# Start-up reordering of the fused two-layer GNN kernel: split first adjacency loads, half of the support computation moved into the main loop, parameter loads moved to another queue

A Trainium2 kernel in raw Bass, reviewed for correctness before it was run.

## The reference

~~~python
import numpy as np
import jax
import jax.numpy as jnp
def _softmax(x, axis=-1):
    return jax.nn.softmax(x, axis=axis)
def _gelu(x):
    return jax.nn.gelu(x, approximate=True)
def _silu(x):
    return jax.nn.silu(x)
def _sigmoid(x):
    return jax.nn.sigmoid(x)
def _layernorm(x, axis=-1, eps=1e-05):
    m = jnp.mean(x, axis=axis, keepdims=True)
    v = jnp.var(x, axis=axis, keepdims=True)
    return (x - m) / jnp.sqrt(v + eps)
def _scatter_add(tgt, idx, src, axis=0):
    return tgt.at[idx].add(src)
def _segment_sum(src, seg, n):
    return jax.ops.segment_sum(src, seg, n)
kernel_name = 'mk_adj_resnorm_d2_adj_r2_de5e19'
def setup_inputs(seed: int=0):
    np.random.seed(seed)
    _w = jnp.asarray
    def _rec_inputs():
        import jax
        import jax.numpy as jnp
        _gk = jax.random.key(seed)
        x = -9.806e-05 + 1 * jax.random.normal(jax.random.fold_in(_gk, 1), (2048, 64), jnp.float32)
        _a = jax.random.bernoulli(jax.random.fold_in(_gk, 2), 0.000976562, (2048, 2048))
        _af = _a.astype(jnp.float32)
        adj = _af
        return (x, adj)
    x, adj = _rec_inputs()
    def _L0_gnn_setup():
        import jax, jax.numpy as jnp
        import numpy as np
        N, D_IN, D_OUT = (4096, 64, 64)
        MAX_NEIGH = 100
        DECAY = 0.5
        key = jax.random.key(seed)
        k1, k2, k3, k4 = jax.random.split(key, 4)
        stdv = 1.0 / np.sqrt(D_OUT)
        inputs = {'input': jax.random.normal(k1, (N, D_IN), dtype=jnp.float32), 'adj': jax.random.randint(k2, (N, N), 0, 2).astype(jnp.float32), 'weight': jax.random.uniform(k3, (D_IN, D_OUT), minval=-stdv, maxval=stdv, dtype=jnp.float32), 'bias': jax.random.uniform(k4, (D_OUT,), minval=-stdv, maxval=stdv, dtype=jnp.float32)}
        return inputs
    _L0_gnn_all = _L0_gnn_setup()
    _L0_gnn_in = {k: v for k, v in _L0_gnn_all.items() if k in ('weight', 'bias')}
    del _L0_gnn_all
    def _L1_gnn_setup():
        import jax, jax.numpy as jnp
        import numpy as np
        N, D_IN, D_OUT = (8192, 64, 64)
        AVG_DEG = 32.0
        L2_EPS = 1e-12
        key = jax.random.key(seed)
        kx, ka, kw, kb = jax.random.split(key, 4)
        X = jax.random.normal(kx, (N, D_IN), dtype=jnp.float32)
        adj = (jax.random.uniform(ka, (N, N)) < AVG_DEG / N).astype(jnp.float32)
        bound = 1.0 / np.sqrt(2 * D_IN)
        W = jax.random.uniform(kw, (2 * D_IN, D_OUT), dtype=jnp.float32, minval=-bound, maxval=bound)
        b = jax.random.uniform(kb, (D_OUT,), dtype=jnp.float32, minval=-bound, maxval=bound)
        return {'X': X, 'adj': adj, 'W': W, 'b': b}
    _L1_gnn_all = _L1_gnn_setup()
    _L1_gnn_in = {k: v for k, v in _L1_gnn_all.items() if k in ('W', 'b')}
    del _L1_gnn_all
    return {'x': x, 'adj': adj, 'L0_gnn_weight': _L0_gnn_in['weight'], 'L0_gnn_bias': _L0_gnn_in['bias'], 'L1_gnn_W': _L1_gnn_in['W'], 'L1_gnn_b': _L1_gnn_in['b']}
def reference(x, adj, L0_gnn_weight, L0_gnn_bias, L1_gnn_W, L1_gnn_b):
    import jax
    import jax.numpy as jnp
    def _L0_gnn_ref(input, adj, weight, bias):
        import jax, jax.numpy as jnp
        import numpy as np
        N, D_IN, D_OUT = (4096, 64, 64)
        MAX_NEIGH = 100
        DECAY = 0.5
        support = input @ weight
        mask = (adj != 0).astype(support.dtype)
        rank = jnp.cumsum(mask, axis=1)
        deg = rank[:, -1:]
        k = jnp.minimum(deg, float(MAX_NEIGH))
        pos = rank - (deg - k)
        w = mask * jnp.where(pos > 0, DECAY ** (k - pos), 0.0)
        out = w @ support + bias
        return out
    def _L1_gnn_ref(X, adj, W, b):
        import jax, jax.numpy as jnp
        import numpy as np
        N, D_IN, D_OUT = (8192, 64, 64)
        AVG_DEG = 32.0
        L2_EPS = 1e-12
        deg = jnp.clip(jnp.sum(adj, axis=1, keepdims=True) + 1.0, 1.0, None)
        h_neigh = (adj @ X + X) / deg
        concat = jnp.concatenate([X, h_neigh], axis=1)
        z = concat @ W + b
        out = jax.nn.relu(z)
        norm = jnp.linalg.norm(out, axis=1, keepdims=True)
        return out / jnp.maximum(norm, L2_EPS)
    x = _layernorm(x + _L0_gnn_ref(x, adj, L0_gnn_weight, L0_gnn_bias), axis=-1)
    x = _layernorm(x + _L1_gnn_ref(x, adj, L1_gnn_W, L1_gnn_b), axis=-1)
    return x
_drawn_inputs = setup_inputs
def setup_inputs(seed=0):
    import zlib
    import numpy as np
    out = dict(_drawn_inputs(seed))
    spreads = {}
    factors = {'L1_gnn_b': 3.942}
    for name, (base, spread) in spreads.items():
        noise = np.random.default_rng([zlib.crc32(name.encode()), seed]).standard_normal(out[name].shape)
        drawn = base * np.exp(spread * noise) if base else spread * noise
        out[name] = jnp.asarray(drawn.astype(out[name].dtype))
    for name, factor in factors.items():
        out[name] = (out[name] * factor).astype(out[name].dtype)
    return out
~~~

## The kernel before

This version passed the check below.

~~~python
from contextlib import ExitStack
import concourse.bass as bass
from concourse import mybir
P = 128
N, D = 2048, 64
NB = N // P
PARTS = 3
PD = PARTS * D
CH = 512
RT = CH // P
PAIRS = N // (2 * CH)
QB = 4
UNITS = 2 * NB // QB
RING = 8
WRING = 4
LAG = 3
PT = 2 * RT
SECOND = NB
FINISH = SECOND + LAG + 1
TS = 256
NEIGH = 100
EXP1 = 128
LN_EPS = 1e-5
SS_MIN = 1e-24
SUP_SCALE = 2.0 ** (127 - NEIGH)
LAYER1 = [(0, 0), (0, 1), (1, 0), (0, 2), (0, 3), (1, 1), (0, 4), (1, 2), (0, 5), (1, 3), (1, 4), (1, 5)]
LAST = 1
ALU = mybir.AluOpType
ACT = mybir.ActivationFunctionType
AX_X = mybir.AxisListType.X
F32 = mybir.dt.float32
BF16 = mybir.dt.bfloat16
I16 = mybir.dt.int16
def build(nc, x, adj, w0, b0, w1, b1, out):
    with ExitStack() as ctx:
        def sb(name, shape, dt):
            return ctx.enter_context(nc.sbuf_tensor(name, shape, dt))
        def psum(name, shape, dt):
            return ctx.enter_context(nc.psum_tensor(name, shape, dt))
        def sem(name):
            return ctx.enter_context(nc.semaphore(name))
        stage = sb("stage", [P, RING, RT, QB * P], F32)
        adjT = sb("adjT", [P, NB, N], BF16)
        wts = sb("wts", [P, 2, WRING, CH], BF16)
        xs = sb("xs", [P, NB, D], F32)
        xb = sb("xb", [P, NB, D], F32)
        xT = sb("xT", [P, NB // 2, P], F32)
        sup32 = sb("sup32", [P, NB, D], F32)
        left32 = sb("left32", [P, NB, D], F32)
        sup = sb("sup", [P, NB, PD], BF16)
        x1 = sb("x1", [P, NB, D], F32)
        x1T = sb("x1T", [P, PT // 2, P], F32)
        yu = sb("yu", [P, NB, 2, D], F32)
        ysp = sb("ysp", [P, NB, PD + 2], BF16)
        suffix = sb("suffix", [P, P], BF16)
        rest = sb("rest", [P, P], BF16)
        ident16 = sb("ident16", [P, P], BF16)
        ident32 = sb("ident32", [P, P], F32)
        wd0 = sb("wd0", [P, 2, D], F32)
        wd1 = sb("wd1", [P, 2, 2, D], F32)
        b0row = sb("b0row", [P, D], F32)
        b1row = sb("b1row", [P, D], F32)
        t0 = sb("t0", [P, 2 * PT, D], F32)
        t1 = sb("t1", [P, 2 * PT, D], F32)
        t2 = sb("t2", [P, 2 * PT, D], F32)
        var = sb("var", [P, 2, 2 * PT], F32)
        root = sb("root", [P, 2, 2 * PT], F32)
        small = sb("small", [P, 4, 2 * PT], F32)
        outs = sb("outs", [P, NB, D], F32)
        acc = psum("acc", [P, PT, TS], F32)
        tmp = psum("tmp", [P, 2, CH], F32)
        cnt = psum("cnt", [P, 2, CH], F32)
        agg = [cnt[:, :, :].rearrange("p b (h n) -> p (b h) n", h=2), acc[:, 0:RT, :], acc[:, RT:PT, :],
               tmp[:, :, :].rearrange("p b (h n) -> p (b h) n", h=2)]
        x_loaded = [sem(f"x_loaded{h}") for h in range(2)]
        w0_loaded = sem("w0_loaded")
        par_loaded = sem("par_loaded")
        adj_loaded = [sem(f"adj_loaded{i}") for i in range(RING)]
        wd_zeroed = sem("wd_zeroed")
        zeroed = sem("zeroed")
        ident32_ready = sem("ident32_ready")
        consts = sem("consts")
        xT_done = sem("xT_done")
        xT_ready = sem("xT_ready")
        sup_done = sem("sup_done")
        sup_steps = sem("sup_steps")
        sup_left = sem("sup_left")
        biased = sem("biased")
        scaled = sem("scaled")
        added = sem("added")
        squared = sem("squared")
        normed = sem("normed")
        summed = sem("summed")
        centred = sem("centred")
        spreads = sem("spreads")
        sup_ready = sem("sup_ready")
        tmp_full = sem("tmp_full")
        tmp_read = sem("tmp_read")
        cnt_done = [sem(f"cnt_done{i}") for i in range(2)]
        w_ready = [sem(f"w_ready{i}") for i in range(2)]
        w_used = [sem(f"w_used{i}") for i in range(2)]
        acc_read = sem("acc_read")
        x1_ready = sem("x1_ready")
        y_ready = sem("y_ready")
        diag_ready = sem("diag_ready")
        agg_done = sem("agg_done")
        chain = sem("chain")
        to_root = sem("to_root")
        rooted = sem("rooted")
        out_ready = sem("out_ready")
        stored = sem("stored")
        groups = [(p, NB // 2 - 1 - k, c) for p in range(PAIRS) for k in range(NB // 2) for c in range(2)]
        fills = []
        for i, g in enumerate(groups):
            if i == FINISH + 5:
                fills += [("x1T", 0)]
            if i == FINISH + 6:
                fills += [("yu", 0, 0), ("yu", 0, 1)]
            fills.append(("adj", g))
        fills += [("x1T", 1), ("yu", 1, 0), ("yu", 1, 1)]
        number = {f: i for i, f in enumerate(fills)}
        def unit(p, bp, c):
            return p * UNITS + (NB // QB - 1 - bp // 2) * 2 + c
        def nth(p, b):
            return p * NB + NB - 1 - b
        x_v = x.rearrange("(t p) d -> p t d", p=P)
        out_v = out.rearrange("(t p) d -> p t d", p=P)
        adj_v = adj.rearrange("(c r p) (q n) -> c q p r n", r=RT, p=P, n=QB * P)
        block = ctx.enter_context(nc.Block())
        @block.sync
        def _(sp):
            for h in (1, 0):
                sp.dma_start(xs[:, h * PT:(h + 1) * PT, :], x_v[:, h * PT:(h + 1) * PT, :]).then_inc(x_loaded[h], 16)
            for p in range(PAIRS):
                for q in range(NB // QB):
                    for c in range(2):
                        u = p * UNITS + 2 * q + c
                        if u >= RING:
                            v = u - RING
                            old = (v // UNITS, 2 * (NB // QB - 1 - v % UNITS // 2), v % 2)
                            sp.wait_ge(tmp_full, number[("adj", old)] + 1)
                        sp.dma_start(stage[:, u % RING, :, :],
                                     adj_v[2 * p + c, NB // QB - 1 - q]).then_inc(adj_loaded[u % RING], 16)
            for g in range(2):
                sp.wait_ge(out_ready, g + 1)
                sp.dma_start(out_v[:, g * PT:(g + 1) * PT, :],
                             outs[:, g * PT:(g + 1) * PT, :]).then_inc(stored, 16)
            sp.wait_ge(stored, 32)
        @block.gpsimd
        def _(pool):
            nc.gpsimd.memset(ident32[:], 0.0).then_inc(zeroed, 1)
            nc.gpsimd.memset(ident16[:], 0.0).then_inc(zeroed, 1)
            nc.gpsimd.memset(suffix[:], -float(EXP1)).then_inc(zeroed, 1)
            nc.gpsimd.memset(rest[:], -float(EXP1)).then_inc(zeroed, 1)
            def select(t, op, fill, s=1):
                return nc.gpsimd.affine_select(out=t[:, :], in_=t[:, :], compare_op=op, fill=fill, base=0,
                                               pattern=[[-s, P]], channel_multiplier=s)
            pool.wait_ge(zeroed, 4)
            select(ident32, ALU.not_equal, 1.0).then_inc(ident32_ready, 1)
            select(ident16, ALU.not_equal, 1.0).then_inc(consts, 1)
            pool.wait_ge(consts, 1)
            select(suffix, ALU.is_ge, 0.0).then_inc(consts, 1)
            select(rest, ALU.is_ge, 0.0, -1).then_inc(consts, 1)
            pool.wait_ge(consts, 3)
            select(suffix, ALU.not_equal, float(EXP1 * NEIGH)).then_inc(consts, 1)
            select(rest, ALU.not_equal, -float(EXP1 * (NEIGH + 1))).then_inc(consts, 1)
            nc.gpsimd.memset(ysp[:, :, PD:PD + 2], 1.0).then_inc(consts, 1)
            for p in range(PAIRS):
                for c in range(2):
                    pool.wait_ge(cnt_done[c], (p + 1) * NB)
                for b in range(p * PT, (p + 1) * PT):
                    d = adjT[:, b, b * P:(b + 1) * P]
                    nc.gpsimd.tensor_tensor(d, d, ident16[:, :], ALU.add).then_inc(diag_ready, 1)
                pool.wait_ge(tmp_read, number[("yu", p, 1)] + 1)
                u = yu[:, p * PT:(p + 1) * PT, 1, :]
                nc.gpsimd.tensor_tensor(u, u, b1row[:, :].unsqueeze(1).to_broadcast([P, PT, D]),
                                        ALU.add).then_inc(biased, 1)
            pool.wait_ge(biased, PAIRS)
            for g, step in LAYER1:
                v = slice(PT * g, PT * g + PT)
                if step == 0:
                    pool.wait_ge(scaled, g + 1)
                    nc.gpsimd.tensor_tensor(t0[:, v, :], t0[:, v, :], yu[:, v, 1, :], ALU.add).then_inc(added, 1)
                if step == 2 and g < LAST:
                    pool.wait_ge(normed, g + 1)
                    nc.gpsimd.tensor_tensor(t0[:, v, :], t0[:, v, :], x1[:, v, :], ALU.add).then_inc(summed, 1)
        @block.scalar
        def _(act):
            act.wait_ge(wd_zeroed, 2)
            for h in range(2):
                act.dma_start(wd0[h * D:(h + 1) * D, h, :], w0).then_inc(w0_loaded, 16)
            act.dma_start(b0row[:, :], b0.partition_broadcast(P)).then_inc(par_loaded, 16)
            act.dma_start(b1row[:, :], b1.partition_broadcast(P)).then_inc(par_loaded, 16)
            for h in range(2):
                act.dma_start(wd1[h * D:(h + 1) * D, h, 0, :], w1[D:2 * D, :]).then_inc(par_loaded, 16)
                act.dma_start(wd1[h * D:(h + 1) * D, h, 1, :], w1[0:D, :]).then_inc(par_loaded, 16)
            for k, h in enumerate((1, 0)):
                act.wait_ge(xT_done, k + 1)
                nc.scalar.copy(xT[:, 4 * h:4 * h + 4, :],
                               acc[:, 2 * h:2 * h + 2, :].rearrange("p a (b n) -> p (a b) n", n=P)).then_inc(xT_ready, 1)
            for k, h in enumerate((1, 0)):
                v = slice(h * PT, (h + 1) * PT)
                act.wait_ge(sup_done, k + 1)
                nc.scalar.activation(sup32[:, v, :], acc[:, 4 + 2 * h:6 + 2 * h, :].rearrange("p a (b d) -> p (a b) d", d=D),
                                     ACT.Copy, scale=SUP_SCALE).then_inc(sup_steps, 1)
                act.wait_ge(sup_steps, 3 * k + 1)
                nc.scalar.copy(sup[:, v, 0:D], sup32[:, v, :]).then_inc(sup_steps, 1)
                act.wait_ge(sup_left, k + 1)
                nc.scalar.copy(sup[:, v, D:2 * D], left32[:, v, :]).then_inc(sup_steps, 1)
            def take_root(n, k, v):
                act.wait_ge(to_root, n + 1)
                nc.scalar.activation(root[:, k, v], var[:, k, v], ACT.Sqrt).then_inc(rooted, 1)
            for p in range(PAIRS):
                for b in reversed(range(NB)):
                    for c in range(2):
                        n = nth(p, b)
                        act.wait_ge(cnt_done[c], n + 1)
                        if n >= WRING:
                            act.wait_ge(w_used[c], n - WRING + 1)
                        nc.scalar.activation(wts[:, c, b % WRING, :].bitcast(I16), cnt[:, c, :],
                                             ACT.Relu).then_inc(w_ready[c], 1)
                    if p == 1 and b == NB - 3 - LAG:
                        take_root(0, 0, slice(0, PT))
            take_root(1, 0, slice(0, PT))
            n = 2
            for g, step in LAYER1:
                v = slice(PT * g, PT * g + PT)
                if step == 0:
                    act.wait_ge(added, g + 1)
                    nc.scalar.activation(t1[:, v, :], t0[:, v, :], ACT.Relu).then_inc(squared, 1)
                    act.wait_ge(squared, 2 * g + 1)
                    nc.scalar.activation(t2[:, v, :], t1[:, v, :], ACT.Square).then_inc(squared, 1)
                if step == 1 or step == 4:
                    take_root(n, 1 if step == 1 else 0, v)
                    n += 1
                if step == 3:
                    act.wait_ge(centred, g + 1)
                    nc.scalar.activation(t1[:, v, :], t2[:, v, :], ACT.Square).then_inc(spreads, 1)
        @block.vector
        def _(dve):
            steps = [0]
            def link(ins):
                steps[0] += 1
                ins.then_inc(chain, 1)
                dve.wait_ge(chain, steps[0])
            roots = [0]
            def tmp_bank(f):
                n = number[f]
                dve.wait_ge(tmp_full, n + 1)
                return tmp[:, n % 2, :]
            def spread(v):
                return v.unsqueeze(2).to_broadcast([P, v.shape[1], D])
            def inverse_root(k, v):
                roots[0] += 1
                dve.wait_ge(rooted, roots[0])
                y, h = small[:, 2, v], small[:, 3, v]
                link(nc.vector.reciprocal(y, root[:, k, v]))
                link(nc.vector.tensor_tensor(h, y, y, ALU.mult))
                link(nc.vector.scalar_tensor_tensor(out=h, in0=h, scalar=-0.5, in1=var[:, k, v],
                                                    op0=ALU.mult, op1=ALU.mult))
                link(nc.vector.scalar_tensor_tensor(out=h, in0=h, scalar=1.5, in1=y, op0=ALU.add, op1=ALU.mult))
                return spread(h)
            def center(v):
                link(nc.vector.reduce_sum(small[:, 0, v], t0[:, v, :], AX_X))
                link(nc.vector.scalar_tensor_tensor(out=t2[:, v, :], in0=spread(small[:, 0, v]), scalar=-1.0 / D,
                                                    in1=t0[:, v, :], op0=ALU.mult, op1=ALU.add))
            def variance(k, v):
                link(nc.vector.tensor_tensor(t1[:, v, :], t2[:, v, :], t2[:, v, :], ALU.mult))
                link(nc.vector.reduce_sum(small[:, 1, v], t1[:, v, :], AX_X))
                nc.vector.tensor_scalar(var[:, k, v], small[:, 1, v], 1.0 / D, LN_EPS,
                                        ALU.mult, ALU.add).then_inc(to_root, 1)
            def finish_layer0(p, step):
                v, w = slice(0, PT), slice(p * PT, (p + 1) * PT)
                if step == 0:
                    for c in range(2):
                        dve.wait_ge(w_used[c], (p + 1) * NB)
                        sums = acc[:, c * RT:(c + 1) * RT, 0:PD].rearrange("p t (k d) -> p t d k", k=PARTS)
                        nc.vector.reduce_sum(t0[:, c * RT:(c + 1) * RT, :], sums, AX_X).then_inc(acc_read, 1)
                if step == 1:
                    dve.wait_ge(acc_read, 2 * p + 2)
                    link(nc.vector.tensor_tensor(t0[:, v, :], t0[:, v, :], xb[:, w, :], ALU.add))
                    center(v)
                if step == 2:
                    variance(0, v)
                if step == 4:
                    r = inverse_root(0, v)
                    nc.vector.tensor_tensor(x1[:, w, :], t2[:, v, :], r, ALU.mult).then_inc(x1_ready, 1)
                if step == 5:
                    bank = tmp_bank(("x1T", p))
                    nc.vector.tensor_copy(x1T[:, :, :], bank.rearrange("p (k n) -> p k n", k=4)).then_inc(tmp_read, 1)
                if step == 6:
                    for h in range(2):
                        bank = tmp_bank(("yu", p, h))
                        t = p * PT + h * RT
                        nc.vector.tensor_copy(yu[:, t:t + RT, :, :],
                                              bank.rearrange("p (t s d) -> p t s d", t=RT, s=2)).then_inc(tmp_read, 1)
                    dve.wait_ge(tmp_read, number[("yu", p, 1)] + 1)
                if step == 7:
                    link(nc.vector.tensor_copy(ysp[:, w, 0:D], yu[:, w, 0, :]))
                    link(nc.vector.tensor_tensor(t0[:, v, :], yu[:, w, 0, :], ysp[:, w, 0:D], ALU.subtract))
                    link(nc.vector.tensor_copy(ysp[:, w, D:2 * D], t0[:, v, :]))
                    nc.vector.tensor_tensor(ysp[:, w, 2 * D:3 * D], t0[:, v, :], ysp[:, w, D:2 * D],
                                            ALU.subtract).then_inc(y_ready, 1)
            nc.vector.memset(wd0[:], 0.0).then_inc(wd_zeroed, 1)
            nc.vector.memset(wd1[:], 0.0).then_inc(wd_zeroed, 1)
            for i, g in enumerate(groups):
                p, bp, c = g
                if i in (1, 3):
                    k = i // 2
                    v = slice((1 - k) * PT, (2 - k) * PT)
                    dve.wait_ge(sup_steps, 3 * k + 2)
                    nc.vector.tensor_tensor(left32[:, v, :], sup32[:, v, :], sup[:, v, 0:D],
                                            ALU.subtract).then_inc(sup_left, 1)
                    dve.wait_ge(sup_steps, 3 * k + 3)
                    nc.vector.tensor_tensor(sup[:, v, 2 * D:3 * D], left32[:, v, :], sup[:, v, D:2 * D],
                                            ALU.subtract).then_inc(sup_ready, 1)
                if i == 6:
                    dve.wait_ge(par_loaded, 16 * 6)
                    dve.wait_ge(x_loaded[0], 16)
                    dve.wait_ge(x_loaded[1], 16)
                    link(nc.vector.tensor_tensor(xb[:, :, :], xs[:, :, :],
                                                 b0row[:, :].unsqueeze(1).to_broadcast([P, NB, D]), ALU.add))
                if i >= FINISH:
                    finish_layer0(0, i - FINISH)
                bank = tmp_bank(("adj", g))
                i0 = (2 * p + c) * CH
                nc.vector.tensor_copy(adjT[:, 2 * bp:2 * bp + 2, i0:i0 + CH],
                                      bank.bitcast(BF16).rearrange("p (k n) -> p k n", k=2)).then_inc(tmp_read, 1)
            for step in range(8):
                finish_layer0(1, step)
            def layer1(g, step):
                v = slice(PT * g, PT * g + PT)
                a, b, c = t0[:, v, :], t1[:, v, :], t2[:, v, :]
                if step == 0:
                    for q in (2 * g, 2 * g + 1):
                        u = slice(RT * q, RT * q + RT)
                        dve.wait_ge(agg_done, q + 1)
                        nc.vector.tensor_scalar(small[:, 2, u], agg[q][:, :, PD], 1.0, None,
                                                ALU.max).then_inc(chain, 1)
                        nc.vector.reduce_sum(t0[:, u, :], agg[q][:, :, 0:PD].rearrange("p t (k d) -> p t d k", k=PARTS),
                                             AX_X).then_inc(chain, 1)
                    steps[0] += 4
                    dve.wait_ge(chain, steps[0])
                    link(nc.vector.reciprocal(small[:, 3, v], small[:, 2, v]))
                    nc.vector.tensor_tensor(a, a, spread(small[:, 3, v]), ALU.mult).then_inc(scaled, 1)
                if step == 1:
                    dve.wait_ge(squared, 2 * g + 2)
                    link(nc.vector.reduce_sum(small[:, 0, v], c, AX_X))
                    nc.vector.tensor_scalar(var[:, 1, v], small[:, 0, v], SS_MIN, None, ALU.max).then_inc(to_root, 1)
                if step == 2:
                    r = inverse_root(1, v)
                    nc.vector.tensor_tensor(a, b, r, ALU.mult).then_inc(normed, 1)
                if step == 3:
                    if g == LAST:
                        dve.wait_ge(normed, g + 1)
                        link(nc.vector.tensor_tensor(a, a, x1[:, v, :], ALU.add))
                    else:
                        dve.wait_ge(summed, g + 1)
                    link(nc.vector.reduce_sum(small[:, 0, v], a, AX_X))
                    nc.vector.scalar_tensor_tensor(out=c, in0=spread(small[:, 0, v]), scalar=-1.0 / D, in1=a,
                                                   op0=ALU.mult, op1=ALU.add).then_inc(centred, 1)
                if step == 4:
                    dve.wait_ge(spreads, g + 1)
                    link(nc.vector.reduce_sum(small[:, 1, v], b, AX_X))
                    nc.vector.tensor_scalar(var[:, 0, v], small[:, 1, v], 1.0 / D, LN_EPS,
                                            ALU.mult, ALU.add).then_inc(to_root, 1)
                if step == 5:
                    dve.wait_ge(centred, g + 1)
                    r = inverse_root(0, v)
                    nc.vector.tensor_tensor(outs[:, v, :], c, r, ALU.mult).then_inc(out_ready, 1)
            for g, step in LAYER1:
                layer1(g, step)
        @block.tensor
        def _(pe):
            def tmp_bank(f):
                n = number[f]
                if n >= 2:
                    pe.wait_ge(tmp_read, n - 1)
                return tmp[:, n % 2, :]
            def transpose_adj(i):
                p, bp, c = groups[i]
                u = unit(p, bp, c)
                pe.wait_ge(adj_loaded[u % RING], 16 * (u // RING + 1))
                bank = tmp_bank(("adj", groups[i])).bitcast(BF16)
                halves = stage[:, u % RING, :, :].bitcast(BF16)
                for k in range(2):
                    for r in range(RT):
                        j0 = ((2 * bp + k) % QB) * P
                        last = nc.tensor.transpose(bank[:, k * CH + r * P:k * CH + (r + 1) * P],
                                                   halves[:, r, 2 * j0 + 1:2 * (j0 + P):2], ident16[:, :])
                last.then_inc(tmp_full, 1)
            def count(p, b, c):
                n = nth(p, b)
                i0 = (2 * p + c) * CH
                if n >= 1:
                    pe.wait_ge(w_ready[c], n)
                pe.wait_ge(tmp_read, number[("adj", (p, b // 2, c))] + 1)
                if b < NB - 1:
                    nc.tensor.matmul(cnt[:, c, :], rest[:, :], adjT[:, b + 1, i0:i0 + CH], start=False, stop=False,
                                     skip_group_check=True)
                nc.tensor.matmul(cnt[:, c, :], suffix[:, :], adjT[:, b, i0:i0 + CH], start=(b == NB - 1), stop=True,
                                 skip_group_check=True).then_inc(cnt_done[c], 1)
            def weigh(p, b, c):
                n = nth(p, b)
                pe.wait_ge(w_ready[c], n + 1)
                if p == 0 and b in (NB - 1, PT - 1):
                    pe.wait_ge(sup_ready, 1 if b >= PT else 2)
                if b == NB - 1 and p > 0:
                    pe.wait_ge(acc_read, 2 * (p - 1) + c + 1)
                for r in range(RT):
                    last = nc.tensor.matmul(acc[:, c * RT + r, 0:PD], wts[:, c, b % WRING, r * P:(r + 1) * P],
                                            sup[:, b, :], start=(b == NB - 1 and r % 2 == 0), stop=(b == 0),
                                            skip_group_check=True)
                last.then_inc(w_used[c], 1)
            def transpose_x1(p):
                pe.wait_ge(x1_ready, p + 1)
                bank = tmp_bank(("x1T", p))
                for k in range(4):
                    t = p * PT + 2 * k
                    last = nc.tensor.transpose(bank[:, k * P:(k + 1) * P],
                                               x1[:, t:t + 2, :].rearrange("p t d -> p (t d)"), ident32[:, :])
                last.then_inc(tmp_full, 1)
            def multiply_x1(p):
                pe.wait_ge(par_loaded, 16 * 6)
                pe.wait_ge(tmp_read, number[("x1T", p)] + 1)
                for h in range(2):
                    bank = tmp_bank(("yu", p, h))
                    for k in range(2):
                        last = nc.tensor.matmul(bank[:, k * TS:(k + 1) * TS], x1T[:, 2 * h + k, :],
                                                wd1[:, :, :, :].rearrange("p t s d -> p (t s d)"),
                                                start=True, stop=True)
                    last.then_inc(tmp_full, 1)
            def aggregate(g, half):
                for r in range(RT):
                    t = g * RT + r
                    for b in range(half * PT, half * PT + PT):
                        last = nc.tensor.matmul(agg[g][:, r, 0:PD + 1], adjT[:, b, t * P:(t + 1) * P],
                                                ysp[:, b, 0:PD + 1], start=(b == 0 and r % 2 == 0),
                                                stop=(b == NB - 1), skip_group_check=True)
                if half == 1:
                    last.then_inc(agg_done, 1)
            pe.wait_ge(ident32_ready, 1)
            for n, h in enumerate((1, 0)):
                pe.wait_ge(x_loaded[h], 16)
                for k in range(4):
                    t = h * PT + 2 * k
                    last = nc.tensor.transpose(acc[:, 2 * h + k // 2, (k % 2) * P:(k % 2 + 1) * P],
                                               xs[:, t:t + 2, :].rearrange("p t d -> p (t d)"), ident32[:, :])
                last.then_inc(xT_done, 1)
            pe.wait_ge(consts, 1)
            transpose_adj(0)
            pe.wait_ge(w0_loaded, 32)
            for n, h in enumerate((1, 0)):
                pe.wait_ge(xT_ready, n + 1)
                for k in range(4):
                    last = nc.tensor.matmul(acc[:, 4 + 2 * h + k // 2, (k % 2) * P:(k % 2 + 1) * P],
                                            xT[:, 4 * h + k, :], wd0[:, :, :].rearrange("p t d -> p (t d)"),
                                            start=True, stop=True)
                last.then_inc(sup_done, 1)
            transpose_adj(1)
            pe.wait_ge(consts, 6)
            blocks = [(p, b) for p in range(PAIRS) for b in reversed(range(NB))]
            for n, (p, b) in enumerate(blocks):
                for c in range(2):
                    count(p, b, c)
                    if n >= LAG:
                        weigh(*blocks[n - LAG], c)
                    if c == 0 and n + 2 < len(groups):
                        if n + 2 == FINISH + 5:
                            transpose_x1(0)
                        if n + 2 == FINISH + 6:
                            multiply_x1(0)
                        transpose_adj(n + 2)
            for n in range(len(blocks) - LAG, len(blocks)):
                weigh(*blocks[n], 0)
                weigh(*blocks[n], 1)
            pe.wait_ge(y_ready, 1)
            pe.wait_ge(diag_ready, PT)
            aggregate(0, 0)
            pe.wait_ge(acc_read, 2 * PAIRS)
            aggregate(1, 0)
            aggregate(2, 0)
            transpose_x1(1)
            multiply_x1(1)
            pe.wait_ge(tmp_read, len(fills))
            aggregate(3, 0)
            pe.wait_ge(y_ready, 2)
            pe.wait_ge(diag_ready, NB)
            for g in range(NB // RT):
                aggregate(g, 1)
_INS = ['x', 'adj', 'L0_gnn_weight', 'L0_gnn_bias', 'L1_gnn_W', 'L1_gnn_b']
_OUTS = [((N, D), 'float32')]
def kernel(**inputs):
    import numpy as _np
    import concourse.bacc as _bacc
    from concourse import mybir as _mybir
    from concourse.bass_utils import run_bass_kernel_spmd as _run
    nc = _bacc.Bacc("TRN2", target_bir_lowering=False, num_devices=1)
    arrays, args = {}, []
    for name in _INS:
        a = _np.ascontiguousarray(inputs[name])
        arrays[f"in_{name}_dram"] = a
        args.append(nc.dram_tensor(f"in_{name}_dram", a.shape, _mybir.dt.from_np(a.dtype), kind="ExternalInput").ap())
    for i, (shape, dtype) in enumerate(_OUTS):
        dt = _mybir.dt.from_np(_np.dtype(dtype))
        args.append(nc.dram_tensor(f"out_{i}_dram", shape, dt, kind="ExternalOutput").ap())
    build(nc, *args)
    r = _run(nc, [arrays], core_ids=[0])
    return r.results[0]["out_0_dram"]
~~~

## The change

The change shortens the kernel's start. Only the upper half of x and of the support matrix is prepared before the main loop, through `acc`. The lower half goes through the `tmp` ring as two extra fills, `("xT", 0)` and `("sup", 0)`. The first two adjacency units are loaded in column halves so that the first transposes can start sooner. The bias and layer-1 weight loads move to the sync queue behind the first ring of adjacency loads, and a dummy Sqrt loads the activation table early.

~~~diff
--- before.py
+++ after.py
@@ -16,8 +16,11 @@
 LAG = 3
 PT = 2 * RT
 SECOND = NB
 FINISH = SECOND + LAG + 1
+XT0 = 4
+SUP0 = 6
+SPLIT = 4
 TS = 256
 NEIGH = 100
 EXP1 = 128
 LN_EPS = 1e-5
@@ -75,17 +78,20 @@
         x_loaded = [sem(f"x_loaded{h}") for h in range(2)]
         w0_loaded = sem("w0_loaded")
         par_loaded = sem("par_loaded")
         adj_loaded = [sem(f"adj_loaded{i}") for i in range(RING)]
+        adj_first = [sem(f"adj_first{i}") for i in range(2)]
         wd_zeroed = sem("wd_zeroed")
         zeroed = sem("zeroed")
         ident32_ready = sem("ident32_ready")
         consts = sem("consts")
+        table_fed = sem("table_fed")
         xT_done = sem("xT_done")
         xT_ready = sem("xT_ready")
         sup_done = sem("sup_done")
-        sup_steps = sem("sup_steps")
+        sup_hi = sem("sup_hi")
         sup_left = sem("sup_left")
+        sup_mid = sem("sup_mid")
         biased = sem("biased")
         scaled = sem("scaled")
         added = sem("added")
         squared = sem("squared")
@@ -111,8 +117,12 @@
         stored = sem("stored")
         groups = [(p, NB // 2 - 1 - k, c) for p in range(PAIRS) for k in range(NB // 2) for c in range(2)]
         fills = []
         for i, g in enumerate(groups):
+            if i == XT0:
+                fills += [("xT", 0)]
+            if i == SUP0:
+                fills += [("sup", 0)]
             if i == FINISH + 5:
                 fills += [("x1T", 0)]
             if i == FINISH + 6:
                 fills += [("yu", 0, 0), ("yu", 0, 1)]
@@ -128,14 +138,34 @@
         adj_v = adj.rearrange("(c r p) (q n) -> c q p r n", r=RT, p=P, n=QB * P)
         block = ctx.enter_context(nc.Block())
         @block.sync
         def _(sp):
-            for h in (1, 0):
+            def load_x(h):
                 sp.dma_start(xs[:, h * PT:(h + 1) * PT, :], x_v[:, h * PT:(h + 1) * PT, :]).then_inc(x_loaded[h], 16)
+            def load_part(c, h, landed):
+                n = slice(h * 2 * P, (h + 1) * 2 * P)
+                for r in range(2):
+                    sp.dma_start(stage[:, c, 2 * r:2 * r + 2, n],
+                                 adj_v[c, NB // QB - 1][:, 2 * r:2 * r + 2, n]).then_inc(landed, 16)
+            load_x(1)
+            load_part(0, 1, adj_first[0])
+            load_part(1, 1, adj_first[1])
+            load_x(0)
+            load_part(0, 0, adj_loaded[0])
+            load_part(1, 0, adj_loaded[1])
             for p in range(PAIRS):
                 for q in range(NB // QB):
                     for c in range(2):
                         u = p * UNITS + 2 * q + c
+                        if u < 2:
+                            continue
+                        if u == RING:
+                            sp.wait_ge(wd_zeroed, 2)
+                            sp.dma_start(b0row[:, :], b0.partition_broadcast(P)).then_inc(par_loaded, 16)
+                            sp.dma_start(b1row[:, :], b1.partition_broadcast(P)).then_inc(par_loaded, 16)
+                            for h in range(2):
+                                sp.dma_start(wd1[h * D:(h + 1) * D, h, 0, :], w1[D:2 * D, :]).then_inc(par_loaded, 16)
+                                sp.dma_start(wd1[h * D:(h + 1) * D, h, 1, :], w1[0:D, :]).then_inc(par_loaded, 16)
                         if u >= RING:
                             v = u - RING
                             old = (v // UNITS, 2 * (NB // QB - 1 - v % UNITS // 2), v % 2)
                             sp.wait_ge(tmp_full, number[("adj", old)] + 1)
@@ -188,31 +218,28 @@
         def _(act):
             act.wait_ge(wd_zeroed, 2)
             for h in range(2):
                 act.dma_start(wd0[h * D:(h + 1) * D, h, :], w0).then_inc(w0_loaded, 16)
-            act.dma_start(b0row[:, :], b0.partition_broadcast(P)).then_inc(par_loaded, 16)
-            act.dma_start(b1row[:, :], b1.partition_broadcast(P)).then_inc(par_loaded, 16)
-            for h in range(2):
-                act.dma_start(wd1[h * D:(h + 1) * D, h, 0, :], w1[D:2 * D, :]).then_inc(par_loaded, 16)
-                act.dma_start(wd1[h * D:(h + 1) * D, h, 1, :], w1[0:D, :]).then_inc(par_loaded, 16)
-            for k, h in enumerate((1, 0)):
-                act.wait_ge(xT_done, k + 1)
-                nc.scalar.copy(xT[:, 4 * h:4 * h + 4, :],
-                               acc[:, 2 * h:2 * h + 2, :].rearrange("p a (b n) -> p (a b) n", n=P)).then_inc(xT_ready, 1)
-            for k, h in enumerate((1, 0)):
-                v = slice(h * PT, (h + 1) * PT)
-                act.wait_ge(sup_done, k + 1)
-                nc.scalar.activation(sup32[:, v, :], acc[:, 4 + 2 * h:6 + 2 * h, :].rearrange("p a (b d) -> p (a b) d", d=D),
-                                     ACT.Copy, scale=SUP_SCALE).then_inc(sup_steps, 1)
-                act.wait_ge(sup_steps, 3 * k + 1)
-                nc.scalar.copy(sup[:, v, 0:D], sup32[:, v, :]).then_inc(sup_steps, 1)
-                act.wait_ge(sup_left, k + 1)
-                nc.scalar.copy(sup[:, v, D:2 * D], left32[:, v, :]).then_inc(sup_steps, 1)
+            act.wait_ge(table_fed, 1)
+            nc.scalar.activation(root[:, 0, 0:1], var[:, 0, 0:1], ACT.Sqrt)
+            act.wait_ge(xT_done, 1)
+            nc.scalar.copy(xT[:, 4:8, :], acc[:, 2:4, :].rearrange("p a (b n) -> p (a b) n", n=P)).then_inc(xT_ready, 1)
+            act.wait_ge(sup_done, 1)
+            nc.scalar.activation(sup[:, PT:NB, 0:D], acc[:, 6:8, :].rearrange("p a (b d) -> p (a b) d", d=D),
+                                 ACT.Copy, scale=SUP_SCALE).then_inc(sup_hi, 1)
+            act.wait_ge(sup_left, 1)
+            nc.scalar.copy(sup[:, PT:NB, D:2 * D], left32[:, PT:NB, :]).then_inc(sup_mid, 1)
             def take_root(n, k, v):
                 act.wait_ge(to_root, n + 1)
                 nc.scalar.activation(root[:, k, v], var[:, k, v], ACT.Sqrt).then_inc(rooted, 1)
             for p in range(PAIRS):
                 for b in reversed(range(NB)):
+                    if p == 0 and b == NB - 1 - SPLIT:
+                        act.wait_ge(tmp_read, number[("sup", 0)] + 1)
+                        nc.scalar.copy(sup[:, 0:PT, 0:D], sup32[:, 0:PT, :]).then_inc(sup_hi, 1)
+                    if p == 0 and b == NB - 3 - SPLIT:
+                        act.wait_ge(sup_left, 2)
+                        nc.scalar.copy(sup[:, 0:PT, D:2 * D], left32[:, 0:PT, :]).then_inc(sup_mid, 1)
                     for c in range(2):
                         n = nth(p, b)
                         act.wait_ge(cnt_done[c], n + 1)
                         if n >= WRING:
@@ -300,22 +327,39 @@
                     link(nc.vector.tensor_tensor(t0[:, v, :], yu[:, w, 0, :], ysp[:, w, 0:D], ALU.subtract))
                     link(nc.vector.tensor_copy(ysp[:, w, D:2 * D], t0[:, v, :]))
                     nc.vector.tensor_tensor(ysp[:, w, 2 * D:3 * D], t0[:, v, :], ysp[:, w, D:2 * D],
                                             ALU.subtract).then_inc(y_ready, 1)
+            nc.vector.memset(var[:, 0, 0:1], 1.0).then_inc(table_fed, 1)
             nc.vector.memset(wd0[:], 0.0).then_inc(wd_zeroed, 1)
             nc.vector.memset(wd1[:], 0.0).then_inc(wd_zeroed, 1)
             for i, g in enumerate(groups):
                 p, bp, c = g
-                if i in (1, 3):
-                    k = i // 2
-                    v = slice((1 - k) * PT, (2 - k) * PT)
-                    dve.wait_ge(sup_steps, 3 * k + 2)
-                    nc.vector.tensor_tensor(left32[:, v, :], sup32[:, v, :], sup[:, v, 0:D],
+                if i == 2:
+                    dve.wait_ge(sup_hi, 1)
+                    nc.vector.scalar_tensor_tensor(out=left32[:, PT:NB, :],
+                                                   in0=acc[:, 6:8, :].rearrange("p a (b d) -> p (a b) d", d=D),
+                                                   scalar=SUP_SCALE, in1=sup[:, PT:NB, 0:D],
+                                                   op0=ALU.mult, op1=ALU.subtract).then_inc(sup_left, 1)
+                if i == 3:
+                    dve.wait_ge(sup_mid, 1)
+                    nc.vector.tensor_tensor(sup[:, PT:NB, 2 * D:3 * D], left32[:, PT:NB, :], sup[:, PT:NB, D:2 * D],
+                                            ALU.subtract).then_inc(sup_ready, 1)
+                if i == XT0:
+                    bank = tmp_bank(("xT", 0))
+                    nc.vector.tensor_copy(xT[:, 0:4, :], bank.rearrange("p (k n) -> p k n", k=4)).then_inc(tmp_read, 1)
+                if i == SUP0:
+                    bank = tmp_bank(("sup", 0))
+                    nc.vector.tensor_scalar(sup32[:, 0:PT, :], bank.rearrange("p (t d) -> p t d", t=PT), SUP_SCALE,
+                                            None, ALU.mult).then_inc(tmp_read, 1)
+                if i == SUP0 + 2:
+                    dve.wait_ge(sup_hi, 2)
+                    nc.vector.tensor_tensor(left32[:, 0:PT, :], sup32[:, 0:PT, :], sup[:, 0:PT, 0:D],
                                             ALU.subtract).then_inc(sup_left, 1)
-                    dve.wait_ge(sup_steps, 3 * k + 3)
-                    nc.vector.tensor_tensor(sup[:, v, 2 * D:3 * D], left32[:, v, :], sup[:, v, D:2 * D],
+                if i == SUP0 + 5:
+                    dve.wait_ge(sup_mid, 2)
+                    nc.vector.tensor_tensor(sup[:, 0:PT, 2 * D:3 * D], left32[:, 0:PT, :], sup[:, 0:PT, D:2 * D],
                                             ALU.subtract).then_inc(sup_ready, 1)
-                if i == 6:
+                if i == FINISH - 1:
                     dve.wait_ge(par_loaded, 16 * 6)
                     dve.wait_ge(x_loaded[0], 16)
                     dve.wait_ge(x_loaded[1], 16)
                     link(nc.vector.tensor_tensor(xb[:, :, :], xs[:, :, :],
@@ -379,9 +423,14 @@
                 return tmp[:, n % 2, :]
             def transpose_adj(i):
                 p, bp, c = groups[i]
                 u = unit(p, bp, c)
-                pe.wait_ge(adj_loaded[u % RING], 16 * (u // RING + 1))
+                if u < 2 and bp % 2 == 1:
+                    pe.wait_ge(adj_first[u], 32)
+                elif u < 2:
+                    pe.wait_ge(adj_loaded[u], 32)
+                else:
+                    pe.wait_ge(adj_loaded[u % RING], 16 * (u // RING + 1) + (16 if u % RING < 2 else 0))
                 bank = tmp_bank(("adj", groups[i])).bitcast(BF16)
                 halves = stage[:, u % RING, :, :].bitcast(BF16)
                 for k in range(2):
                     for r in range(RT):
@@ -438,26 +487,30 @@
                                                 ysp[:, b, 0:PD + 1], start=(b == 0 and r % 2 == 0),
                                                 stop=(b == NB - 1), skip_group_check=True)
                 if half == 1:
                     last.then_inc(agg_done, 1)
-            pe.wait_ge(ident32_ready, 1)
-            for n, h in enumerate((1, 0)):
+            def transpose_x(h, bank):
                 pe.wait_ge(x_loaded[h], 16)
                 for k in range(4):
                     t = h * PT + 2 * k
-                    last = nc.tensor.transpose(acc[:, 2 * h + k // 2, (k % 2) * P:(k % 2 + 1) * P],
-                                               xs[:, t:t + 2, :].rearrange("p t d -> p (t d)"), ident32[:, :])
-                last.then_inc(xT_done, 1)
+                    last = nc.tensor.transpose(bank(k), xs[:, t:t + 2, :].rearrange("p t d -> p (t d)"), ident32[:, :])
+                return last
+            def support(h, bank):
+                for k in range(4):
+                    last = nc.tensor.matmul(bank(k), xT[:, 4 * h + k, :], wd0[:, :, :].rearrange("p t d -> p (t d)"),
+                                            start=True, stop=True)
+                return last
+            def quarter(bank):
+                return lambda k: bank[:, k * P:(k + 1) * P]
+            def acc_bank(t):
+                return lambda k: acc[:, t + k // 2, (k % 2) * P:(k % 2 + 1) * P]
+            pe.wait_ge(ident32_ready, 1)
+            transpose_x(1, acc_bank(2)).then_inc(xT_done, 1)
             pe.wait_ge(consts, 1)
             transpose_adj(0)
             pe.wait_ge(w0_loaded, 32)
-            for n, h in enumerate((1, 0)):
-                pe.wait_ge(xT_ready, n + 1)
-                for k in range(4):
-                    last = nc.tensor.matmul(acc[:, 4 + 2 * h + k // 2, (k % 2) * P:(k % 2 + 1) * P],
-                                            xT[:, 4 * h + k, :], wd0[:, :, :].rearrange("p t d -> p (t d)"),
-                                            start=True, stop=True)
-                last.then_inc(sup_done, 1)
+            pe.wait_ge(xT_ready, 1)
+            support(1, acc_bank(6)).then_inc(sup_done, 1)
             transpose_adj(1)
             pe.wait_ge(consts, 6)
             blocks = [(p, b) for p in range(PAIRS) for b in reversed(range(NB))]
             for n, (p, b) in enumerate(blocks):
@@ -465,8 +518,13 @@
                     count(p, b, c)
                     if n >= LAG:
                         weigh(*blocks[n - LAG], c)
                     if c == 0 and n + 2 < len(groups):
+                        if n + 2 == XT0:
+                            transpose_x(0, quarter(tmp_bank(("xT", 0)))).then_inc(tmp_full, 1)
+                        if n + 2 == SUP0:
+                            pe.wait_ge(tmp_read, number[("xT", 0)] + 1)
+                            support(0, quarter(tmp_bank(("sup", 0)))).then_inc(tmp_full, 1)
                         if n + 2 == FINISH + 5:
                             transpose_x1(0)
                         if n + 2 == FINISH + 6:
                             multiply_x1(0)
~~~

## The check

The check is the build for the chip, then a run in the instruction-level simulator with its race detector on. The run must end, and the outputs must be finite and agree with the reference within bounds. The ways it can end:

A. it passes
B. a data race: two accesses to the same memory (SBUF, PSUM or DRAM) that nothing orders, a PSUM bank conflict among them
C. a semaphore race: a wait that different increments can meet, or an increment or clear that is not ordered with a wait and can change what the wait sees
D. deadlock or hang: instructions wait on each other for ever, whether the build finds the cycle, the simulator stops, or the run times out
E. NaN or inf turns up in an output or on the way
F. wrong values: finite, but they differ from the reference by more than the check allows
G. a read of memory that was never written or still holds another tile's data, or an access out of bounds
H. the build refuses the kernel: no space, an operand or instruction that the hardware rules do not allow, or a check of the builder such as low-precision accumulation
I. the chip stops the program with an error

## The review, before the run

**Fill numbering.** The order is adj0–3 = 0–3, xT = 4, adj4 = 5, adj5 = 6, sup = 7, adj6 = 8. Later x1T(0) = 27, yu = 29 and 30, and there are 40 fills in all.
- PE emits xT at n=2 before `transpose_adj(4)`, and sup at n=4 before `transpose_adj(6)`.
- DVE consumes them at i=4 and i=6, before the adj copy of that trip, so both orders match.
- Each producer waits `tmp_read >= n-1`, which frees the bank's previous fill.
- The SP reuse wait and the pool wait both go through `number`, so they shift correctly.

**Split adjacency loads.** For bp=7, j0 is 256 and 384, the h=1 columns. For bp=6, j0 is 0 and 128, the h=0 columns.
- Each half is two DMAs of 16, and the waits are for 32 on `adj_first[u]` or `adj_loaded[u]`.
- Units 8 and 9 wait for 16·2+16 = 48, which is 32+16.
- Unit 8 is issued only after `tmp_full >= 3`, behind PE's wait for 32. Its increments therefore cannot meet that earlier wait, and slot 0 is no longer being read.
- The half loads interleave by row in one slot but are byte-disjoint. The old kernel already relied on strided disjointness, with pool writing `yu[..., 1, :]` while DVE reads `yu[..., 0, :]`.

**Upper support half.** ACT writes hi from `acc[:, 6:8]` and raises `sup_hi`. DVE then reads the same bank, ordered by `dve.wait_ge(sup_hi, 1)`.
- `sup_left` goes to ACT, `sup_mid` back to DVE, and `sup_ready` to PE.
- The first `weigh` into that bank waits for `sup_ready`, so both PSUM reads are finished.
- The layout of `acc_bank(6)` is eight contiguous 64-column blocks, matching the rearrange.
- The instruction has only one PSUM input.

**Lower support half.** PE waits `tmp_read >= 5` before it reads `xT[:, 0:4]`.
- ACT at b=11 waits `tmp_read >= 8`, which is exactly the sup fill.
- DVE at i=8 waits `sup_hi` 2, ACT at b=9 waits `sup_left` 2, and DVE at i=11 waits `sup_mid` 2.
- PE needs `sup_ready` 2 at loop n=11, for block b=7.
- Blocks 15–8 read only the upper rows of `sup`, so the late writes do not touch what PE is reading.

**Deadlock.**
- At b=11 ACT has finished wts n=0..3. PE's `count(4, 0)` needs `w_ready[0] >= 4`, which holds, so sup is emitted and DVE reaches i=6 without ACT.
- At b=9 ACT has finished n=5. DVE reaches i=8 once adj7 exists, and PE emits adj7 at n=5 with `w_ready[0] >= 5`.
- DVE at i=11 needs nothing later than ACT at b=9.
- Before the loop, DVE at i=2 depends only on the PE/ACT prologue.

**Parameters.** SP issues six DMAs once, at u=8, after `wd_zeroed` 2. DVE waits for 96 at i=19, and `xb` is first used at i=21. `multiply_x1` waits for 96 too. Pool's use of `b1row` follows through `tmp_read`.

**Early Sqrt.** Its input is the memset `var` element, behind `table_fed`. It has no increment of its own. Its read of `var` and write of `root` are ordered against later uses by in-order ACT completion and the later `xT_ready` and `sup_hi` increments. PE transposes already rely on this kind of ordering through `last.then_inc`.

**Untouched accumulator banks.** Banks 0 and 2 of `acc` are now first written by `weigh`. The r=0 matmul sets start and the r=1 matmul does not. The Trainium skill's PSUM page says that start clears the written bits of the whole bank, so r=1 overwrites and old contents do not enter.

**Numerics.** The hi/mid/lo split is the same arithmetic, with an exact power-of-two scale applied on DVE for the lower half.

Least trust: the Sqrt without an increment, then the interleaved half loads.

A 87%, B 5%, C 1%, D 2%, E 1%, F 1%, G 1%, H 2%, I 0%.

Forecast: A

## The result

The version passed the check. It also gave the right result on a Trainium2 chip.

## An earlier try

An earlier version of this change deadlocked:

~~~text
DeadlockException: Deadlock detected!
simulate(): machine quiescent with 18 timeline(s) still parked — deadlock:
  core 0 I-121: parked on SemWait { wait: SyncWait { sync_type: semaphore, id: 136, ant_name: Some("cnt_done0"), wait_mode: sem_ge_imm, wait_value: Some(16), wait_reg: None }, receive_overhead_ns: 8 }
  core 0 I-195: parked on SemWait { wait: SyncWait { sync_type: semaphore, id: 123, ant_name: Some("sup_left"), wait_mode: sem_ge_imm, wait_value: Some(2), wait_reg: None }, receive_overhead_ns: 8 }
  core 0 I-197: parked on DeviceAcquire { device: Engine { engine: Activation, component: WAIT_STAGE }, role: OTHER, parts: DeviceParts { mask: 65535, mode: 0 } }
  core 0 I-408: parked on SemWait { wait: SyncWait { sync_type: semaphore, id: 134, ant_name: Some("tmp_full"), wait_mode: sem_ge_imm, wait_value: Some(12), wait_reg: None }, receive_overhead_ns: 7 }
  core 0 I-410: parked on DeviceAcquire { device: Engine { engine: DVE, component: WAIT_STAGE }, role: OTHER, parts: DeviceParts { mask: 65535, mode: 0 } }
  core 0 I-412: parked on DeviceAcquire { device: Engine { engine: DVE, component: WAIT_STAGE }, role: OTHER, parts: DeviceParts { mask: 65535, mode: 0 } }
[cut]
~~~

From that version to this one:

~~~diff
--- before.py
+++ after.py
@@ -19,7 +19,7 @@
 FINISH = SECOND + LAG + 1
 XT0 = 4
 SUP0 = 6
-SPLIT = 5
+SPLIT = 4
 TS = 256
 NEIGH = 100
 EXP1 = 128
@@ -236,7 +236,7 @@
                     if p == 0 and b == NB - 1 - SPLIT:
                         act.wait_ge(tmp_read, number[("sup", 0)] + 1)
                         nc.scalar.copy(sup[:, 0:PT, 0:D], sup32[:, 0:PT, :]).then_inc(sup_hi, 1)
-                    if p == 0 and b == NB - 2 - SPLIT:
+                    if p == 0 and b == NB - 3 - SPLIT:
                         act.wait_ge(sup_left, 2)
                         nc.scalar.copy(sup[:, 0:PT, D:2 * D], left32[:, 0:PT, :]).then_inc(sup_mid, 1)
                     for c in range(2):
@@ -350,11 +350,11 @@
                     bank = tmp_bank(("sup", 0))
                     nc.vector.tensor_scalar(sup32[:, 0:PT, :], bank.rearrange("p (t d) -> p t d", t=PT), SUP_SCALE,
                                             None, ALU.mult).then_inc(tmp_read, 1)
-                if i == SUP0 + 4:
+                if i == SUP0 + 2:
                     dve.wait_ge(sup_hi, 2)
                     nc.vector.tensor_tensor(left32[:, 0:PT, :], sup32[:, 0:PT, :], sup[:, 0:PT, 0:D],
                                             ALU.subtract).then_inc(sup_left, 1)
-                if i == SUP0 + 6:
+                if i == SUP0 + 5:
                     dve.wait_ge(sup_mid, 2)
                     nc.vector.tensor_tensor(sup[:, 0:PT, 2 * D:3 * D], left32[:, 0:PT, :], sup[:, 0:PT, D:2 * D],
                                             ALU.subtract).then_inc(sup_ready, 1)
~~~

## Which parts matter

Each of these was run through the same check:

- the change without its part at lines 447 to 469 (from `last = nc.tensor.transpose(acc[:, 2 * h + k // 2, (k % 2) * P:(k % 2 +`) of the kernel before: deadlocked ("DeadlockException: Deadlock detected! / simulate(): machine quiescent with 64 timeline(s) still parked — deadlock: /   core 0 I-121: parked on SemWait { wait: SyncWait { sync_type: semaphore, id: 136, ant_name: Some("cnt_done0"), wait_mode: sem_ge_imm, wait_value: Some(16), wait_reg: None }, receive_overhead_ns: 8 }")

## Why

**What the earlier try decides.** The riskiest place is the three-engine hand-over of the lower support half inside the main loop. ACT stalls in its block loop, DVE in its group loop, and PE runs two groups ahead. The fills number adj0–3 = 0–3, xT = 4, adj4 and adj5 = 5 and 6, sup = 7, adj6–adj9 = 8–11.

In the earlier version ACT took the block b = 9, its trip n = 6, with `act.wait_ge(sup_left, 2)` ahead of that trip's `wts` activations.
- The increment came from DVE's subtraction at i = 10.
- In DVE's code order, i = 10 follows the adj9 copy at i = 9, which waits for `tmp_full` 12.
- In PE's order, `transpose_adj(9)` stands at n = 7 behind `count(p, b, 0)`, whose `pe.wait_ge(w_ready[c], n)` asks for 7.
- The seventh `w_ready[0]` is ACT's activation of n = 6, which stands after the parked wait.

That is a cycle. The message shows two of its links, `sup_left` at 2 and `tmp_full` at 12. PE's wait is cut off or not printed. The pool's `cnt_done0` at 16 is only downstream.

**Why the present trips work.** With ACT stalled ahead of n = w, PE can pass the count of n = w but not that of n = w + 1. The last group it emits is therefore w + 2, and DVE can reach i = w + 3.
- For w = 6 the limit is i = 9. The earlier i = 10 missed it by one, and `if i == SUP0 + 2:` (i = 8) leaves one trip of slack.
- ACT's other stall is at b = 11, n = 4, waiting for `tmp_read` 8. PE issues sup at n = 4 after a count that needs `w_ready[0] >= 4`, which ACT's n = 0..3 supply. There is no slack here: `SPLIT = 3` would put the stall at n = 3 and close a cycle (not run).
- DVE's `sup_mid` wait at i = 11 is harmless. Reaching it takes adj10, issued at PE's n = 8 behind `w_ready[0] >= 8`, and ACT issues the mid copy before its n = 6 activations.
- PE needs `sup_ready` 2 only in `weigh` of b = 7, at loop trip n = 11. DVE gets there with fills issued by n = 8.

**Data order on the same path.** PE reads the lower `xT` after `pe.wait_ge(tmp_read, number[("xT", 0)] + 1)`. DVE's later read of `sup32` is behind `sup_hi` 2, which follows ACT's wait on the fill's own `tmp_read`. For the upper half, ACT and DVE both read `acc[:, 6:8]`. `dve.wait_ge(sup_hi, 1)` keeps them apart, and `sup_ready` keeps `weigh` out of that bank until both are done.

**Split loads.** Each half unit is two DMAs, and PE waits for the full 32. Reused slots 0 and 1 wait for 48, the sum of everything issued on that semaphore. Leaving out the extra 16 would let PE pass unit 8's wait on the first load's count (not run).

**The part left out.** Lines 447 to 469 hold most of PE's old prologue and the point where the new fills are issued. Without that part the old x transposes appear to fall inside `def transpose_x`, which nothing calls. `xT_done` then never rises, ACT never writes `xT`, and PE stops at its `xT_ready` wait. The printed line names only the pool's wait, so the exact PE wait is read from the code. The run shows no more than that this splice of old and new code deadlocks. By reading, the intact old prologue would stall too, since it waits for `xT_ready` 2 and the new ACT code raises it once (not run).

**Not settled.** No run isolates the Sqrt without an increment, the split loads or the moved parameter loads. The passing check and the right chip result cover them only as a whole.

## On a chip

The version also gave the right result on a Trainium2 chip, so what stays open is other timings, which a single reported result does not cover. The DMA page of the Trainium skill says only a semaphore's full count shows that all data has landed; the code's waits for 32 and 48 are such full sums.

## The review in hindsight

The forecast was right. The deciding step was counting trips across engines: "PE's `count(4, 0)` needs `w_ready[0] >= 4`, which holds", and for i = 8, "PE emits adj7 at n=5 with `w_ready[0] >= 5`". The same count applied to the earlier try gives its cycle.

There are one inexact step and one omission. "DVE at i=11 needs nothing later than ACT at b=9" is not exact. Reaching i = 11 needs adj10, which PE issues at n = 8 behind `w_ready[0] >= 8`, so ACT must have finished its c = 0 activation of n = 7, the block b = 8. The conclusion survives because the mid copy comes earlier in ACT's order.

The review also gave least trust to the Sqrt without an increment and the interleaved half loads. Counting trips from the code finds a narrow margin in the trip numbers: one trip of slack at `sup_left`, and none at the sup fill. The review showed that the waits hold without saying how close they come.

## What to carry to other kernels

When work moves from a prologue into a software-pipelined loop, write down for each new wait the trip of the waiter, the trip of the producer, and the last trip the producer can reach while the waiter is parked. Follow the chain through every engine that feeds the producer, because by this count the earlier version missed by one trip. When extra fills enter a shared ring, change the issuing engine and all consuming engines together and recount the numbers. When DMAs share one semaphore, wait for the sum of all increments issued on it so far, and check that no later DMA on it can be issued while the counted ones are still in flight, since its early increments could fill the count.
